# A change to a kernel

A Trainium2 kernel in raw Bass. Each change is traced through the code before it is run; then its result is given, and at the end why.

## The inputs

From the reference program:

~~~python
kernel_name = 'mk_adaln_d1_jaxref_r8_900f2b'
~~~

The reference program's inputs, by name, type and shape:

~~~text
L0_attn_x: float32 [8, 512, 128]
L0_attn_W_in: float32 [384, 128]
L0_attn_W_zxbcdt: float32 [772, 128]
L0_attn_conv_w: float32 [512, 4]
L0_attn_conv_b: float32 [512]
L0_attn_dt_bias: float32 [4]
L0_attn_A_log: float32 [4]
L0_attn_D_param: float32 [4]
L0_attn_norm_pre_w: float32 [128]
L0_attn_norm_gated_w: float32 [256]
L0_attn_W_out: float32 [128, 256]
L0_ffn_w_router: float32 [128, 8]
L0_ffn_w1: float32 [8, 128, 512]
L0_ffn_b1: float32 [8, 512]
L0_ffn_w2: float32 [8, 512, 128]
L0_ffn_b2: float32 [8, 128]
L0_c: float32 [8, 128]
L0_wmod: float32 [128, 768]
~~~

## The kernel

This version passes the check below. Parts that the changes do not touch are left out, as marked.

~~~python
import numpy as np
import concourse.bass as bass
from concourse import mybir
from contextlib import ExitStack
P = 128
F32 = mybir.dt.float32
ALU = mybir.AluOpType
ACT = mybir.ActivationFunctionType
AX = mybir.AxisListType.X
EPS = 1e-5
BIG = 1.0e30
def wait(eng, sem, value):
    if isinstance(value, int) and value <= 0:
        return
    eng.wait_ge(sem, value)
# ... lines 16 to 22 left out
def inside(i, n):
    return not isinstance(i, int) or 0 <= i < n
def build(nc, x, W_in, W_z, conv_w, conv_b, dt_bias, A_log, D_param, norm_pre_w, norm_gated_w, W_out,
          w_router, w1, b1, w2, b2, c_in, wmod, consts, out):
    NB, T, D = x.shape
    NC = T // P
    NT = NB * NC
    NX = norm_gated_w.shape[0] // P
    DI = NX * P
    NH = A_log.shape[0]
    HD = DI // NH
    NBLK = NX + 2
    KC = conv_w.shape[1]
    NE, _, HID = w1.shape
    NK = HID // P
    ZB, XB0, DT0 = 0, DI, DI + NBLK * P
    assert D == P and T == 512
    with ExitStack() as ctx:
        def sb(name, shape, dt=F32):
            return ctx.enter_context(nc.sbuf_tensor(name, shape, dt))
        def pb(name, shape, dt=F32):
            return ctx.enter_context(nc.psum_tensor(name, shape, dt))
        def sem(name):
            return ctx.enter_context(nc.semaphore(name))
        x_sb = sb("x_sb", [P, NB, NC, P])
        qT = sb("qT", [P, NB, T])
        hT = sb("hT", [P, NB, T])
        w1_sb = sb("w1_sb", [P, NE, HID])
        w2_sb = sb("w2_sb", [P, NE, NK, P])
        cst = sb("cst", [P, 3 * P + 2 * T])
        ident, triS, triI = cst[:, 0:P], cst[:, P:2 * P], cst[:, 2 * P:3 * P]
        ropeC, ropeS = cst[:, 3 * P:3 * P + T], cst[:, 3 * P + T:3 * P + 2 * T]
        ones = sb("ones", [P, P])
        eps = sb("eps", [P, 1])
        rows = sb("rows", [64, P])
        NR = NE * NK + NBLK + NX + 1 + NB
        R_B1, R_CB, R_NG, R_NP, R_C = 0, NE * NK, NE * NK + NBLK, NE * NK + NBLK + NX, NE * NK + NBLK + NX + 1
        cols = sb("cols", [P, NR])
        small = sb("small", [1, 3 * NH])
        hb = sb("hb", [P, 3 * NH])
        negA = sb("negA", [P, NH])
# ... lines 64 to 74 stand in the diff
        cwh = sb("cwh", [P, NBLK, KC])
        cbh = sb("cbh", [P, NBLK])
        siluc = sb("siluc", [P, 3, NB])
        mod = sb("mod", [P, 6, NB])
        gsign = sb("gsign", [P, 2, NB])
        gabs = sb("gabs", [P, 2, NB])
        gad = sb("gad", [P, NB, P])
        gbd = sb("gbd", [P, P])
        woB = sb("woB", [P, NB, NX, P])
        gbB = sb("gbB", [P, NB, P])
        st6 = sb("st6", [P, NT, 6])
        mv = sb("mv", [P, 4, NT])
        lnv = sb("lnv", [P, NT])
        rstd = sb("rstd", [P, NT])
        dtT = sb("dtT", [NH, T])
        dtr = sb("dtr", [P, NT, NH])
        dts = sb("dts", [P, 6, NT * NH])
        dt_ = sb("dt_", [P, NT, NH])
        dtA = sb("dtA", [P, NT, NH])
        dec = sb("dec", [P, 3, NT * NH])
        dtdec = sb("dtdec", [P, NT, NH])
        big = sb("big", [P, 8, T])
# ... lines 97 to 108 stand in the diff
        xD = sb("xD", [P, 2, DI])
        zth = sb("zth", [P, 2, DI])
        zs = sb("zs", [P, 2, DI])
        yo = sb("yo", [P, DI])
        yd = sb("yd", [P, DI])
# ... lines 114 to 120 stand in the diff
        ms = sb("ms", [P, 2, 1])
        rg = sb("rg", [P, 2, 1])
        nhalf = sb("nhalf", [P, 1])
        xo = sb("xo", [P, P])
        lgT = sb("lgT", [NE, T])
        lg = sb("lg", [P, NT, NE])
        rt = xbcT[:, 0, :, :].rearrange("p k (a n) -> p (k a) n", n=NT * NE)
        r1 = sb("r1", [P, 6, NT])
        wexp = sb("wexp", [P, NT, NE])
        desc = sb("desc", [P, NE])
        bank = [pb(f"bank{i}", [P, 512]) for i in range(8)]
        s_cst, s_wts, s_x, s_moe = sem("constants_loaded"), sem("weights_loaded"), [sem(f"x_loaded_{b}") for b in range(NB)], sem("moe_weights_loaded")
        s_one, s_pre, s_prd, s_pra = sem("memsets_done"), sem("prep_pe"), sem("prep_dve"), sem("prep_act")
        s_gd, s_gm, s_ge = sem("gate_diag"), sem("gate_mm"), sem("gate_evac")
        s_ag = sem("stats_batch")
        s_st, s_stc, s_rs, s_rl2 = sem("stats_part"), sem("stats_done"), sem("rstd_ready"), sem("rstd_step")
        a_xh, a_T, a_ev, a_q, a_qr = sem("a_normalised"), sem("a_transposed"), sem("a_modulated"), sem("a_q"), sem("a_q_rot")
        a_t1, a_t2, a_rp, a_sq, a_n = sem("a_t1"), sem("a_t2"), sem("a_roped"), sem("a_squared"), sem("a_meansq")
        a_ln, a_ex, a_h = sem("a_ln"), sem("a_rms"), sem("a_h")
        a_d, a_de, a_dT, a_dc = sem("a_dt"), sem("a_dt_evac"), sem("a_dt_T"), sem("a_dt_done")
        s_da, s_dv, s_dp = sem("dt_act"), sem("dt_dve"), sem("dt_pe")
        s_hq = [sem("hq_even"), sem("hq_odd")]
        b_cv, b_acc, b_tap, b_tp, b_cth, b_cs = (sem("b_conv_proj"), sem("b_conv_first"), sem("b_conv_tap"),
# ... lines 144 to 149 stand in the diff
        b_ms, b_rg, b_yT, b_yTe, b_O, b_xo, b_x2 = (sem("b_ms"), sem("b_rg"), sem("b_yT"), sem("b_yT_evac"), sem("b_out"),
                                                    sem("b_xo"), sem("b_x2"))
        c_xh, c_T, c_ev, c_lg, c_le, c_lT, c_lc = (sem("c_normalised"), sem("c_transposed"), sem("c_modulated"), sem("c_logits"),
                                                   sem("c_logits_evac"), sem("c_logits_T"), sem("c_logits_done"))
        s_rt, s_ra = sem("routing_dve"), sem("routing_act")
        s_rt2, d_t = sem("dve_chain"), sem("d_gated")
        h_bank = [0, 1, 2, 5]
# ... lines 157 to 180 stand in the diff
        def _(sp):
            for dst, src in ((cst[:, :], consts), (rows[R_B1:R_CB, :], b1.rearrange("e (k p) -> (e k) p", p=P)),
                             (rows[R_CB:R_NG, :], conv_b.rearrange("(k p) -> k p", p=P)),
                             (rows[R_NG:R_NP, :], norm_gated_w.rearrange("(k p) -> k p", p=P)),
                             (rows[R_NP:R_C, :], norm_pre_w.rearrange("(k p) -> k p", p=P)),
                             (rows[R_C:NR, :], c_in)):
                sp.dma_start(dst, src).then_inc(s_cst, 16)
            for b in range(NB):
# ... lines 189 to 199 stand in the diff
                for par in range(2):
                    fetch(2 * j + par, par)
            with sp.Fori(0, NB) as b:
                sp.wait_ge(d_x, b + 1)
                sp.dma_start(out[bass.ds(b, 1), :, :].rearrange("b (c p) d -> p (b c) d", p=P),
                             x_sb[:, bass.ds(b, 1), :, :].rearrange("p b c d -> p (b c) d")).then_inc(d_st, 16)
            sp.wait_ge(d_st, 16 * NB)
        @block.scalar
        def _(act):
            for dst, src in ((win[:, :], W_in[0:P, :]),
                             (wmod_sb[:, :], wmod), (small[:, 0:NH], dt_bias.rearrange("(a h) -> a h", a=1)),
# ... lines 211 to 216 left out
                act.dma_start(dst, src).then_inc(s_wts, 16)
# ... lines 218 to 221 left out
            nc.scalar.activation(siluc[:, 0, :], cols[:, R_C:NR], ACT.Exp, scale=-1.0).then_inc(s_pra, 1)
            act.wait_ge(s_prd, 2)
            nc.scalar.activation(negA[:, :], hb[:, NH:2 * NH], ACT.Exp).then_inc(s_pra, 1)
            def gates(b):
# ... lines 226 to 229 left out
                nc.scalar.activation(gbB[:, bass.ds(b, 1), :].rearrange("p b d -> p (b d)"), bank[5][:, NX * P:(NX + 1) * P],
                                     ACT.Copy).then_inc(s_ge, 1)
# ... lines 232 to 235 left out
            nc.scalar.activation(lnv[:, :], mv[:, 1, :], ACT.Ln, bias=eps[:, 0:1]).then_inc(s_rl2, 1)
            act.wait_ge(s_rl2, 1)
            nc.scalar.activation(rstd[:, :], lnv[:, :], ACT.Exp, scale=-0.5).then_inc(s_rs, 1)
            def phase_a(s):
                if inside(s, NB):
                    act.wait_ge(a_T, s + 1)
                    wait(act, a_qr, s)
                    nc.scalar.activation(xnT, bank[0][:, :], ACT.Identity, scale=mod[:, 1, bass.ds(s, 1)],
                                         bias=mod[:, 0, bass.ds(s, 1)]).then_inc(a_ev, 1)
# ... lines 245 to 249 left out
                if inside(s - 3, NB):
                    act.wait_ge(a_n, s - 2)
                    wait(act, a_h, s - 3)
                    nc.scalar.activation(rb, bank[3][:, :], ACT.Ln, scale=1.0 / P, bias=eps[:, 0:1]).then_inc(a_ln, 1)
                    act.wait_ge(a_ln, s - 2)
                    nc.scalar.activation(rb, rb, ACT.Exp, scale=-0.5).then_inc(a_ex, 1)
                if inside(s - 4, NB):
                    act.wait_ge(a_d, s - 3)
                    wait(act, a_dT, s - 4)
                    nc.scalar.activation(dtT[:, :], bank[4][0:NH, :], ACT.Copy).then_inc(a_de, 1)
            slots(act, NB, 4, phase_a)
            act.wait_ge(s_dv, 2)
            nc.scalar.activation(dts[:, 2, :], dts[:, 1, :], ACT.Exp, scale=-1.0).then_inc(s_da, 1)
            act.wait_ge(s_dv, 3)
            nc.scalar.activation(dts[:, 4, :], dts[:, 3, :], ACT.Ln).then_inc(s_da, 1)
# ... lines 265 to 309 stand in the diff
            act.wait_ge(s_rl2, 2)
            nc.scalar.activation(rstd[:, :], lnv[:, :], ACT.Exp, scale=-0.5).then_inc(s_rs, 1)
            def phase_c(s):
                if inside(s, NB):
                    act.wait_ge(c_T, s + 1)
                    nc.scalar.activation(hT[:, bass.ds(s, 1), :].rearrange("p b t -> p (b t)"), bank[0][:, :], ACT.Identity,
                                         scale=mod[:, 4, bass.ds(s, 1)], bias=mod[:, 3, bass.ds(s, 1)]).then_inc(c_ev, 1)
                if inside(s - 1, NB):
                    act.wait_ge(c_lg, s)
                    wait(act, c_lT, s - 1)
                    nc.scalar.activation(lgT[:, :], bank[1][0:NE, :], ACT.Copy).then_inc(c_le, 1)
            slots(act, NB, 2, phase_c)
            act.wait_ge(s_rt, 2)
            nc.scalar.activation(rt[:, 2, :], rt[:, 1, :], ACT.Exp).then_inc(s_ra, 1)
            act.preload_act_table(ACT.Gelu_apprx_tanh)
            def gelus(b, first):
                for e in range(NE):
                    for k in range(NK):
# ... lines 328 to 330 left out
                        nc.scalar.activation(big[:, NK * (e % 2) + k, :], bank[h_bank[k]][:, :], ACT.Gelu_apprx_tanh,
                                             bias=cols[:, R_B1 + NK * e + k:R_B1 + NK * e + k + 1]).then_inc(d_g, 1)
# ... lines 333 to 336 left out
        def _(pool):
            nc.gpsimd.memset(ones[:, :], 1.0)
            nc.gpsimd.memset(nhalf[:, :], -0.5)
            for e in range(NE):
                nc.gpsimd.memset(desc[:, e:e + 1], float(NE - e))
            nc.gpsimd.memset(eps[:, :], EPS).then_inc(s_one, 1)
            def phase_a(s):
                if inside(s - 1, NB):
                    pool.wait_ge(a_t2, s)
                    nc.gpsimd.tensor_tensor(qT[:, bass.ds(s - 1, 1), :].rearrange("p b t -> p (b t)"), t1, t2, ALU.add
                                            ).then_inc(a_rp, 1)
                if inside(s - 3, NB):
                    pool.wait_ge(a_ex, s - 2)
                    nc.gpsimd.tensor_tensor(hT[:, bass.ds(s - 3, 1), :].rearrange("p b t -> p (b t)"),
                                            qT[:, bass.ds(s - 3, 1), :].rearrange("p b t -> p (b t)"), rb, ALU.mult
                                            ).then_inc(a_h, 1)
# ... lines 353 to 399 stand in the diff
            nc.vector.tensor_copy(cols[:, :], bank[0][:, 0:NR]).then_inc(s_prd, 1)
            dve.wait_ge(s_pre, 2)
            nc.vector.tensor_copy(hb[:, :], bank[1][:, 0:3 * NH]).then_inc(s_prd, 1)
            dve.wait_ge(s_prd, 2)
            dve.wait_ge(s_wts, 16 * 11)
            dve.wait_ge(s_pra, 2)
            nc.vector.tensor_scalar(negA[:, :], negA[:, :], -1.0, None, ALU.mult)
            nc.vector.tensor_scalar(cwh[:, :, :], cw[:, :, :], 0.5, None, ALU.mult)
            nc.vector.tensor_scalar(cbh[:, :], cols[:, R_CB:R_NG], 0.5, None, ALU.mult)
            nc.vector.tensor_scalar(siluc[:, 1, :], siluc[:, 0, :], 1.0, None, ALU.add).then_inc(s_prd, 1)
# ... lines 410 to 423 left out
            nc.vector.tensor_scalar(wzT[:, 4 * P:DT0 + NH], bank[4][:, 0:DT0 + NH - 4 * P], npw, None, ALU.mult).then_inc(s_prd, 1)
# ... lines 425 to 433 left out
            nc.vector.tensor_scalar(gsign[:, :, :], gsign[:, :, :], -1.0, None, ALU.add).then_inc(s_prd, 1)
# ... lines 435 to 437 left out
            for j in (1, 4):
                nc.vector.tensor_scalar(mod[:, j, :], mod[:, j, :], 1.0, None, ALU.add).then_inc(s_prd, 1)
# ... lines 440 to 448 left out
            def stats(b):
                for c in range(NC):
                    ins = nc.vector.bn_stats(st6[:, bass.ds(NC * b + c, 1), :].rearrange("p a m -> p (a m)"),
# ... lines 452 to 471 left out
            def normalise(b):
                for c in range(NC):
                    ins = nc.vector.tensor_scalar(xh[:, c * P:(c + 1) * P],
# ... lines 475 to 479 left out
            def phase_a(s):
# ... lines 481 to 489 left out
                if inside(s - 5, NB):
                    dve.wait_ge(a_dT, s - 4)
                    nc.vector.tensor_copy(dtr[:, bass.ds(NC * (s - 5), NC), :].rearrange("p c h -> p (c h)"),
                                          bank[5][:, 0:NC * NH]).then_inc(a_dc, 1)
# ... lines 494 to 496 left out
            nc.vector.tensor_tensor(v.rearrange("p (a h) -> p a h", h=NH), dtr[:, :, :],
                                    hb[:, 0:NH].unsqueeze(1).broadcast_to([P, NT, NH]), ALU.add).then_inc(s_dv, 1)
# ... lines 499 to 501 left out
            nc.vector.tensor_scalar(w, u, 1.0, None, ALU.add).then_inc(s_dv, 1)
            chain = [0]
            def link(ins):
                chain[0] += 1
                ins.then_inc(s_rt2, 1)
# ... lines 507 to 509 left out
            link(nc.vector.tensor_scalar(tmp, tmp, -1.0, 0.5, ALU.mult, ALU.add))
            link(nc.vector.tensor_tensor(tmp, tmp, u, ALU.mult))
            link(nc.vector.tensor_scalar(tmp, tmp, -1.0, 1.0, ALU.mult, ALU.add))
# ... lines 513 to 516 left out
            link(nc.vector.tensor_tensor(tmp, tmp, lw, ALU.add))
            dtf = dt_[:, :, :].rearrange("p a h -> p (a h)")
            link(nc.vector.scalar_tensor_tensor(out=dtf, in0=v, scalar=0.0, in1=tmp, op0=ALU.max, op1=ALU.add))
            nc.vector.tensor_tensor(dtA[:, :, :], dt_[:, :, :], negA[:, :].unsqueeze(1).broadcast_to([P, NT, NH]),
                                    ALU.mult).then_inc(s_dv, 1)
            dve.wait_ge(s_da, 3)
# ... lines 523 to 604 stand in the diff
            mean_var(2)
            dve.wait_ge(s_rs, 2)
            def phase_c(s):
                if inside(s, NB):
                    wait(dve, c_T, s)
                    normalise(s).then_inc(c_xh, 1)
                if inside(s - 2, NB):
                    dve.wait_ge(c_lT, s - 1)
                    nc.vector.tensor_copy(lg[:, bass.ds(NC * (s - 2), NC), :].rearrange("p c e -> p (c e)"),
                                          bank[2][:, 0:NC * NE]).then_inc(c_lc, 1)
# ... lines 615 to 642 left out
            def combine(b):
                for e in range(NE):
                    dve.wait_ge(d_o, NE * b + e + 1)
                    wait(dve, d_ac, NE * b + e)
                    for c in range(NC):
                        a, o = accm[:, c * P:(c + 1) * P], bank[3 + e % 2][:, c * P:(c + 1) * P]
                        w = wexp[:, bass.ds(NC * b + c, 1), e]
                        if e == 0:
                            ins = nc.vector.tensor_scalar(a, o, w, None, ALU.mult)
                        else:
                            ins = nc.vector.scalar_tensor_tensor(out=a, in0=o, scalar=w, in1=a, op0=ALU.mult, op1=ALU.add)
# ... lines 654 to 659 left out
                xr = x_sb[:, bass.ds(b, 1), :, :].rearrange("p b c d -> p (b c) d")
# ... lines 661 to 665 left out
        def _(pe):
# ... lines 667 to 676 left out
            for j in range(6):
                mm = nc.tensor.matmul(bank[1][:, 64 + j * NB:64 + (j + 1) * NB], wmod_sb[:, j * P:(j + 1) * P], siluc[:, 1, :],
                                      start=True, stop=True)
            mm.then_inc(s_pre, 1)
            def gates(b):
# ... lines 682 to 686 left out
                nc.tensor.matmul(bank[5][:, NX * P:(NX + 1) * P], ones[:, :], gbd[:, :], start=True, stop=True).then_inc(s_gm, 1)
# ... lines 688 to 691 left out
            def phase_a(s):
                if inside(s, NB):
                    pe.wait_ge(a_xh, s + 1)
                    wait(pe, a_ev, s)
                    for c in range(NC):
                        mm = nc.tensor.transpose(bank[0][:, c * P:(c + 1) * P], xh[:, c * P:(c + 1) * P], ident)
                    mm.then_inc(a_T, 1)
# ... lines 699 to 714 left out
                if inside(s - 5, NB):
                    pe.wait_ge(a_de, s - 4)
                    wait(pe, a_dc, s - 5)
                    for c in range(NC):
                        mm = nc.tensor.matmul(bank[5][:, c * NH:(c + 1) * NH], dtT[:, c * P:(c + 1) * P], ident[0:NH, 0:NH],
                                              start=True, stop=True)
                    mm.then_inc(a_dT, 1)
            pe.wait_ge(s_ge, NB)
            slots(pe, NB, 5, phase_a)
            pe.wait_ge(s_dv, 4)
            dA = dtA[:, :, :].rearrange("p a h -> p (a h)")
# ... lines 726 to 794 stand in the diff
                    wait(pe, c_ev, s)
                    for c in range(NC):
                        mm = nc.tensor.transpose(bank[0][:, c * P:(c + 1) * P], xh[:, c * P:(c + 1) * P], ident)
                    mm.then_inc(c_T, 1)
                if inside(s - 1, NB):
                    pe.wait_ge(c_ev, s)
                    wait(pe, c_le, s - 1)
                    nc.tensor.matmul(bank[1][0:NE, :], wr_sb[:, :], hT[:, bass.ds(s - 1, 1), :].rearrange("p b t -> p (b t)"),
                                     start=True, stop=True).then_inc(c_lg, 1)
                if inside(s - 2, NB):
                    pe.wait_ge(c_le, s - 1)
                    wait(pe, c_lc, s - 2)
                    for c in range(NC):
                        mm = nc.tensor.matmul(bank[2][:, c * NE:(c + 1) * NE], lgT[:, c * P:(c + 1) * P], ident[0:NE, 0:NE],
                                              start=True, stop=True)
                    mm.then_inc(c_lT, 1)
# ... lines 811 to 818 left out
            def down(b, e):
                wait(pe, d_ac, NE * b + e - 1)
                pe.wait_ge(d_g, NE * NK * b + NK * (e + 1))
                for c in range(NC):
                    o = bank[3 + e % 2][:, c * P:(c + 1) * P]
                    nc.tensor.matmul(o, ones[0:1, :], b2_row[:, e, :], start=True, stop=False)
                    for k in range(NK):
                        mm = nc.tensor.matmul(o, big[:, NK * (e % 2) + k, c * P:(c + 1) * P], w2_sb[:, e, k, :],
                                              start=False, stop=(k == NK - 1))
                mm.then_inc(d_o, 1)
# ... lines 829 to 862 left out
~~~

## The check

Each version is built for the chip and then run in the instruction-level simulator with its race detector on. The run must end, and the outputs must be finite and agree with the reference within bounds. A version can fail by a data race, a semaphore race, a deadlock, NaN or inf, wrong values, a read of memory that it has not written, or a refusal by the build. The simulator fills memory that was never written with NaN and refuses most reads of bytes that still belong to an earlier tile. The race detector takes semaphore waits and drains, with what follows from them, as order. Queue order serves between TensorE's matmuls and transposes, except in the row-tile case below; on another engine it does not order a compute instruction's write after an earlier compute instruction's read, whatever the distance. It also counts as data races, when nothing orders them, two engines on one PSUM bank and 32-partition quadrant, reads included; two matmuls from different row tiles of one tiling mode into one bank and quadrant; and two Pool instructions in which different Q7 cores both read or both write the same 16 partitions, the cores being counted from each operand's start partition. A wait on an engine's compute instruction covers its earlier compute instructions. Most reads of SBUF or PSUM bytes last written under another tensor's name are refused, padding included.

## Change 1, to the kernel above

~~~diff
--- before.py
+++ after.py
@@ -64,11 +64,9 @@
         win = sb("win", [P, P])
         wqT = sb("wqT", [P, P])
         wqrT = sb("wqrT", [P, P])
-        wz_nat = sb("wz_nat", [P, NX + NBLK, P])
         wdt_nat = sb("wdt_nat", [NH, P])
         wzT = sb("wzT", [P, DT0 + NH])
         wout_nat = sb("wout_nat", [P, DI])
-        wmod_sb = sb("wmod_sb", [P, 6 * P])
         wr_sb = sb("wr_sb", [P, NE])
         b2_row = sb("b2_row", [1, NE, P])
         cw = sb("cw", [P, NBLK, KC])
@@ -97,12 +95,14 @@
         xh, xnT, t1, t2, sq, rb = (big[:, i, :] for i in range(6))
         hq = sb("hq", [P, 2, 2, T])
         xbcT = sb("xbcT", [P, 2, NBLK, T])
-        acc = [big[:, 0, :], big[:, 1, :]]
-        cth = [big[:, 2, :], big[:, 3, :]]
+        wz_nat = xbcT[:, 0, 0:2, :].rearrange("p k (a d) -> p (k a) d", d=P)[:, 0:NX + NBLK, :]
+        wmod_sb = xbcT[:, 1, 0:2, :].rearrange("p k t -> p (k t)")[:, 0:6 * P]
+        acc = [big[:, j, :] for j in range(4)]
+        cth = [sb("cth_a", [P, T])[:, :], sb("cth_b", [P, T])[:, :]]
         rhsL = [big[:, 4, :], big[:, 5, :]]
         E4 = [big[:, 6, :], big[:, 7, :]]
         M4 = [sb("M4a", [P, NH * P]), sb("M4b", [P, NH * P])]
-        xB = sb("xB", [P, 2, DI + P])
+        xB = sb("xB", [P, NC, DI + P])
         Gm = sb("Gm", [P, P])
         xdt = sb("xdt", [P, 2, DI])
         xdec = sb("xdec", [P, 2, DI])
@@ -114,7 +114,7 @@
         ys = sb("ys", [P, DI])
         yz = sb("yz", [P, 2, DI])
         junk = sb("junk", [P, DI])
-        ynT = sb("ynT", [P, DI])
+        ynT = sb("ynT", [P, 2, DI])
         state = sb("state", [P, 2, DI])
         sdec = sb("sdec", [P, DI])
         ss = sb("ss", [P, 2, 1])
@@ -144,6 +144,7 @@
                                                  sem("b_conv_sum"), sem("b_conv_tanh"), sem("b_conv_out"))
         b_T, b_Te, b_rl, b_L, b_E, b_z, b_th, b_zs = (sem("b_T"), sem("b_T_evac"), sem("b_rhsL"), sem("b_L"), sem("b_E"),
                                                       sem("b_z"), sem("b_z_tanh"), sem("b_zs"))
+        b_St = sem("b_St")
         b_GS, b_Gm, b_M, b_xdt, b_xdec, b_xD = (sem("b_GS"), sem("b_Gm"), sem("b_M"), sem("b_xdt"), sem("b_xdec"), sem("b_xD"))
         b_sd, b_S, b_Y, b_yo, b_yd, b_ys, b_yz, b_ss = (sem("b_sdec"), sem("b_state"), sem("b_Y"), sem("b_yo"), sem("b_yd"),
                                                         sem("b_ysum"), sem("b_yz"), sem("b_ss"))
@@ -157,24 +158,34 @@
         d_h, d_g, d_o, d_ac, d_x, d_st = (sem("d_hidden"), sem("d_gelu"), sem("d_out"), sem("d_acc"),
                                                             sem("d_x"), sem("d_stored"))
         block = ctx.enter_context(nc.Block())
-        def program_b(step):
-            for j in range(NBLK):
-                step(None, None, None, (0, 0), j, (0, 0, j))
-            def batch(b, par, last):
+        LAG_Y, LAG_T, LAG_O = 2, 3, 4
+        CONV0, CONV1, CONV2 = -6, -5, -4
+        def at(b, par, c, lag):
+            db, cc = (c - lag) // NC, (c - lag) % NC
+            b2 = b + db
+            if not inside(b2, NB):
+                return None
+            return NC * b2 + cc, b2, (par + db) % 2, cc
+        def run_b(slot):
+            def batch(b, par):
                 for c in range(NC):
-                    k = NC * b + c
-                    step(k, k - 1 if inside(k - 1, NT) else None, k - 2 if inside(k - 2, NT) else None,
-                         (b, par), c, None if last else (b + 1, 1 - par, c))
-            batch(0, 0, False)
-            return batch
-        def run_b(eng, step):
-            batch = program_b(step)
-            with eng.Fori(0, NB // 2 - 1) as j:
-                batch(2 * j + 1, 1, False)
-                batch(2 * j + 2, 0, False)
-            batch(NB - 1, 1, True)
-            step(None, NT - 1, NT - 2, (NB, 0), 0, None)
-            step(None, None, NT - 1, (NB, 0), 1, None)
+                    slot(b, par, c)
+            for c in (NC - 2, NC - 1):
+                slot(-2, 0, c)
+            for b in (-1, 0, 1):
+                batch(b, b % 2)
+            yield batch
+            for b in range(NB - 2, NB + 1):
+                batch(b, b % 2)
+        def phase_b(eng, slot):
+            for batch in run_b(slot):
+                with eng.Fori(1, NB // 2 - 1) as j:
+                    batch(2 * j, 0)
+                    batch(2 * j + 1, 1)
+        def by_head(ap):
+            return ap.rearrange("p (h q) -> p h q", h=NH)
+        def per_head(ap, n):
+            return ap.unsqueeze(2).broadcast_to([P, NH, n])
         def tokens(ap, b):
             return ap[:, bass.ds(b, 1), :].rearrange("p b t -> p (b t)")
         @block.sync
@@ -189,11 +200,10 @@
                 sp.dma_start(x_sb[:, b, :, :], x[b, :, :].rearrange("(c p) d -> p c d", p=P)).then_inc(s_x[b], 16)
             sp.wait_ge(a_h, NB)
             def fetch(b, par):
+                wait(sp, b_z, NC * (b - 1))
                 wait(sp, b_O, NC * (b - 1))
-                wait(sp, b_z, NC * (b - 1))
                 for i, src in enumerate((hT, qT)):
-                    sp.dma_start(hq[:, par, i, :], src[:, bass.ds(b, 1), :].rearrange("p b t -> p (b t)")
-                                 ).then_inc(s_hq[par], 16)
+                    sp.dma_start(hq[:, par, i, :], tokens(src, b)).then_inc(s_hq[par], 16)
             for par in range(2):
                 fetch(par, par)
             with sp.Fori(1, NB // 2) as j:
@@ -265,45 +275,41 @@
             act.wait_ge(s_dp, 1)
             nc.scalar.activation(dec[:, :, :].rearrange("p a n -> p (a n)"), bank[5][:, 0:3 * NT * NH], ACT.Exp).then_inc(s_da, 1)
             act.preload_act_table_set("exp_and_others")
-            def conv_block(b, par, j):
-                n = NBLK * b + j
-                act.wait_ge(b_cv, n + 1)
-                wait(act, b_cs, n - 1)
-                nc.scalar.activation(acc[j % 2], bank[j % 2][:, :], ACT.Identity, scale=cwh[:, j, KC - 1:KC],
-                                     bias=cbh[:, j:j + 1]).then_inc(b_acc, 1)
-            def conv_tanh(b, par, j):
-                n = NBLK * b + j
-                act.wait_ge(b_tp, n + 1)
-                wait(act, b_cs, n - 1)
-                nc.scalar.activation(cth[j % 2], acc[j % 2], ACT.Tanh).then_inc(b_cth, 1)
-            def step(k, kq, r, bp, c, conv):
-                if r is not None:
-                    act.wait_ge(b_yT, r + 1)
-                    wait(act, b_O, r)
-                    nc.scalar.activation(ynT[:, :], bank[6][:, 0:DI], ACT.Copy).then_inc(b_yTe, 1)
-                if k is not None:
+            def slot(b, par, c):
+                if i := at(b, par, c, 0):
+                    k, _, _, cc = i
                     act.wait_ge(b_T, k + 1)
-                    wait(act, b_Y, k - 1)
-                    wait(act, b_xD, k - 1)
-                    wait(act, b_GS, k)
-                    nc.scalar.activation(xB[:, c % 2, :], bank[2][:, 0:DI + P], ACT.Copy).then_inc(b_Te, 1)
+                    wait(act, b_xD, k - 3)
+                    wait(act, b_St, k - 3)
+                    nc.scalar.activation(xB[:, cc, :], bank[2][:, 0:DI + P], ACT.Copy).then_inc(b_Te, 1)
+                if i := at(b, par, c, LAG_T):
+                    k, _, _, cc = i
+                    act.wait_ge(b_yT, k + 1)
+                    wait(act, b_O, k - 1)
+                    nc.scalar.activation(ynT[:, cc % 2, :], bank[6][:, 0:DI], ACT.Copy).then_inc(b_yTe, 1)
+                    wait(act, b_ms, k - 1)
+                    nc.scalar.activation(junk[:, :], yz[:, cc % 2, :], ACT.Square, scale=float(DI) ** -0.5,
+                                         accum_out=ss[:, cc % 2, :]).then_inc(b_ss, 1)
+                if i := at(b, par, c, 0):
+                    k, _, _, cc = i
                     act.wait_ge(b_L, k + 1)
                     wait(act, b_M, k - 1)
-                    nc.scalar.activation(E4[c % 2], bank[3][:, :], ACT.Exp).then_inc(b_E, 1)
+                    nc.scalar.activation(E4[cc % 2], bank[3][:, :], ACT.Exp).then_inc(b_E, 1)
                     act.wait_ge(b_z, k + 1)
                     wait(act, b_zs, k - 1)
-                    nc.scalar.activation(zth[:, c % 2, :], bank[4][:, 0:DI], ACT.Tanh).then_inc(b_th, 1)
-                if conv is not None:
-                    conv_block(*conv)
-                if kq is not None:
-                    act.wait_ge(b_yz, kq + 1)
-                    wait(act, b_ss, kq)
-                    wait(act, b_ms, kq - 1)
-                    nc.scalar.activation(junk[:, :], yz[:, (c + 1) % 2, :], ACT.Square, scale=float(DI) ** -0.5,
-                                         accum_out=ss[:, (c + 1) % 2, :]).then_inc(b_ss, 1)
-                if conv is not None:
-                    conv_tanh(*conv)
-            run_b(act, step)
+                    nc.scalar.activation(zth[:, cc % 2, :], bank[4][:, 0:DI], ACT.Tanh).then_inc(b_th, 1)
+                if i := at(b, par, c, CONV0):
+                    n, _, _, j = i
+                    act.wait_ge(b_cv, n + 1)
+                    wait(act, b_cs, n - 3)
+                    nc.scalar.activation(acc[j], bank[j % 2][:, :], ACT.Identity, scale=cwh[:, j, KC - 1:KC],
+                                         bias=cbh[:, j:j + 1]).then_inc(b_acc, 1)
+                if i := at(b, par, c, CONV1):
+                    n, _, _, j = i
+                    act.wait_ge(b_tp, n + 1)
+                    wait(act, b_cs, n - 1)
+                    nc.scalar.activation(cth[j % 2], acc[j], ACT.Tanh).then_inc(b_cth, 1)
+            phase_b(act, slot)
             act.preload_act_table_set("natural_log_exp_and_others")
             act.wait_ge(s_stc, 2)
             nc.scalar.activation(lnv[:, :], mv[:, 1, :], ACT.Ln, bias=eps[:, 0:1]).then_inc(s_rl2, 1)
@@ -353,47 +359,50 @@
             slots(pool, NB, 3, phase_a)
             pool.wait_ge(s_dv, 6)
             pool.wait_ge(s_prd, 3)
-            def step(k, kq, r, bp, c, conv):
-                par = c % 2
-                if k is not None:
+            def slot(b, par, c):
+                if i := at(b, par, c, 0):
+                    k, _, _, cc = i
                     wait(pool, b_L, k - 1)
-                    nc.gpsimd.tensor_tensor(rhsL[par].rearrange("p (h l) -> p h l", h=NH),
-                                            triI.unsqueeze(1).broadcast_to([P, NH, P]),
-                                            dtA[:, bass.ds(k, 1), :].rearrange("p a h -> p (a h)").unsqueeze(2)
-                                            .broadcast_to([P, NH, P]), ALU.mult).then_inc(b_rl, 1)
-                if kq is not None and c != 0:
-                    if c != 1:
-                        pool.wait_ge(b_S, bp[0] * (NC - 1) + c - 1)
-                        nc.gpsimd.tensor_tensor(
-                            sdec[:, :].rearrange("p (h q) -> p h q", h=NH),
-                            state[:, c % 2, :].rearrange("p (h q) -> p h q", h=NH),
-                            dec[:, 2, bass.ds(NH * kq, NH)].unsqueeze(2).broadcast_to([P, NH, HD]), ALU.mult
-                        ).then_inc(b_sd, 1)
-                if k is not None:
-                    xv = xB[:, par, 0:DI].rearrange("p (h q) -> p h q", h=NH)
+                    nc.gpsimd.tensor_tensor(by_head(rhsL[cc % 2]), triI.unsqueeze(1).broadcast_to([P, NH, P]),
+                                            per_head(dtA[:, bass.ds(k, 1), :].rearrange("p a h -> p (a h)"), P),
+                                            ALU.mult).then_inc(b_rl, 1)
+                if i := at(b, par, c, 1):
+                    k, kb, _, cc = i
+                    xv = by_head(xB[:, cc, 0:DI])
                     pool.wait_ge(b_Te, k + 1)
-                    if c != NC - 1:
-                        wait(pool, b_GS, k)
-                        nc.gpsimd.tensor_tensor(xdec[:, par, :].rearrange("p (h q) -> p h q", h=NH), xv,
-                                                dtdec[:, bass.ds(k, 1), :].rearrange("p a h -> p (a h)").unsqueeze(2)
-                                                .broadcast_to([P, NH, HD]), ALU.mult).then_inc(b_xdec, 1)
+                    wait(pool, b_Y, k - 1)
+                    nc.gpsimd.tensor_tensor(by_head(xdt[:, cc % 2, :]), xv,
+                                            per_head(dt_[:, bass.ds(k, 1), :].rearrange("p a h -> p (a h)"), HD),
+                                            ALU.mult).then_inc(b_xdt, 1)
+                    if cc != NC - 1:
+                        wait(pool, b_St, k - 1)
+                        nc.gpsimd.tensor_tensor(by_head(xdec[:, cc % 2, :]), xv,
+                                                per_head(dtdec[:, bass.ds(k, 1), :].rearrange("p a h -> p (a h)"), HD),
+                                                ALU.mult).then_inc(b_xdec, 1)
                     wait(pool, b_yd, k - 1)
-                    nc.gpsimd.tensor_tensor(xD[:, par, :].rearrange("p (h q) -> p h q", h=NH), xv,
-                                            hb[:, 2 * NH:3 * NH].unsqueeze(2).broadcast_to([P, NH, HD]), ALU.mult
+                    nc.gpsimd.tensor_tensor(by_head(xD[:, cc % 2, :]), xv, per_head(hb[:, 2 * NH:3 * NH], HD), ALU.mult
                                             ).then_inc(b_xD, 1)
-                if kq is not None:
-                    pool.wait_ge(b_yd, kq + 1)
-                    wait(pool, b_yz, kq)
+                if i := at(b, par, c, LAG_Y):
+                    k, kb, _, cc = i
+                    if cc in (1, 2):
+                        pool.wait_ge(b_S, (NC - 1) * kb + cc)
+                        nc.gpsimd.tensor_tensor(by_head(sdec[:, :]), by_head(state[:, (cc + 1) % 2, :]),
+                                                per_head(dec[:, 2, bass.ds(NH * k, NH)], HD), ALU.mult).then_inc(b_sd, 1)
+                if i := at(b, par, c, LAG_T):
+                    k, _, _, cc = i
+                    q = cc % 2
+                    pool.wait_ge(b_ss, k + 1)
+                    wait(pool, b_rg, k - 1)
+                    nc.gpsimd.tensor_tensor(ms[:, q, :], ss[:, q, :], eps[:, :], ALU.add).then_inc(b_ms, 1)
+                    pool.wait_ge(b_ms, k + 1)
+                    wait(pool, b_xo, k - 1)
+                    nc.gpsimd.tensor_tensor(rg[:, q, :], ms[:, q, :], nhalf[:, :], ALU.pow).then_inc(b_rg, 1)
+                if i := at(b, par, c, LAG_Y):
+                    k, _, _, cc = i
+                    pool.wait_ge(b_yd, k + 1)
+                    wait(pool, b_yz, k)
                     nc.gpsimd.tensor_tensor(ys[:, :], yo[:, :], yd[:, :], ALU.add).then_inc(b_ys, 1)
-                if r is not None:
-                    q = c % 2
-                    pool.wait_ge(b_ss, r + 1)
-                    wait(pool, b_rg, r - 1)
-                    nc.gpsimd.tensor_tensor(ms[:, q, :], ss[:, q, :], eps[:, :], ALU.add).then_inc(b_ms, 1)
-                    pool.wait_ge(b_ms, r + 1)
-                    wait(pool, b_xo, r - 1)
-                    nc.gpsimd.tensor_tensor(rg[:, q, :], ms[:, q, :], nhalf[:, :], ALU.pow).then_inc(b_rg, 1)
-            run_b(pool, step)
+            phase_b(pool, slot)
         @block.vector
         def _(dve):
             dve.wait_ge(s_pre, 1)
@@ -523,82 +532,77 @@
             nc.vector.tensor_tensor(dtdec[:, :, :].rearrange("p a h -> p (a h)"), dtf, dec[:, 0, :], ALU.mult).then_inc(s_dv, 1)
             dve.wait_ge(s_dv, 5)
             nc.vector.memset(state[:, :, :], 0.0).then_inc(s_dv, 1)
-            def conv_taps(b, par, j):
-                n = NBLK * b + j
-                dve.wait_ge(b_acc, n + 1)
-                for i in range(1, KC):
-                    ins = nc.vector.scalar_tensor_tensor(out=acc[j % 2][:, i:T], in0=bank[j % 2][:, 0:T - i],
-                                                         scalar=cwh[:, j, KC - 1 - i:KC - i], in1=acc[j % 2][:, i:T],
-                                                         op0=ALU.mult, op1=ALU.add)
-                    if i < KC - 1:
-                        ins.then_inc(b_tap, 1)
-                        dve.wait_ge(b_tap, (KC - 2) * n + i)
-                ins.then_inc(b_tp, 1)
-            def conv_silu(b, par, j):
-                n = NBLK * b + j
-                dve.wait_ge(b_cth, n + 1)
-                if j < NX + 1:
-                    wait(dve, b_T, NC * (b - 1))
-                wait(dve, b_GS, NC * (b - 1))
-                wait(dve, b_Y, NC * (b - 1))
-                nc.vector.scalar_tensor_tensor(out=xbcT[:, par, j, :], in0=cth[j % 2], scalar=1.0, in1=acc[j % 2],
-                                               op0=ALU.add, op1=ALU.mult).then_inc(b_cs, 1)
-            def heads(ap):
-                return ap.rearrange("p (h q) -> p h q", h=NH)
-            def step(k, kq, r, bp, c, conv):
-                par, qar = c % 2, (c + 1) % 2
-                if k is not None:
-                    dve.wait_ge(b_Te, k + 1)
-                    wait(dve, b_Y, k - 1)
-                    nc.vector.tensor_tensor(heads(xdt[:, par, :]), heads(xB[:, par, 0:DI]),
-                                            dt_[:, bass.ds(k, 1), :].rearrange("p a h -> p (a h)").unsqueeze(2)
-                                            .broadcast_to([P, NH, HD]), ALU.mult).then_inc(b_xdt, 1)
-                if conv is not None:
-                    conv_taps(*conv)
-                if k is not None:
+            def slot(b, par, c):
+                if i := at(b, par, c, CONV2):
+                    n, bw, wpar, j = i
+                    dve.wait_ge(b_cth, n + 1)
+                    wait(dve, b_T if j < NX else b_GS, NC * (bw - 1))
+                    if j == NX + 1:
+                        wait(dve, b_Y, NC * (bw - 1))
+                    nc.vector.scalar_tensor_tensor(out=xbcT[:, wpar, j, :], in0=cth[j % 2], scalar=1.0, in1=acc[j],
+                                                   op0=ALU.add, op1=ALU.mult).then_inc(b_cs, 1)
+                if i := at(b, par, c, 1):
+                    k, _, _, cc = i
                     dve.wait_ge(b_GS, k + 1)
                     nc.vector.tensor_tensor(Gm[:, :], bank[5][:, 0:P], triI, ALU.mult).then_inc(b_Gm, 1)
-                if kq is not None:
-                    dve.wait_ge(b_Y, kq + 1)
-                    if c != 1:
-                        nc.vector.tensor_tensor(heads(yo[:, :]), heads(bank[7][:, DI:2 * DI]),
-                                                dec[:, 1, bass.ds(NH * kq, NH)].unsqueeze(2).broadcast_to([P, NH, HD]),
-                                                ALU.mult)
+                if i := at(b, par, c, 1):
+                    k, _, _, cc = i
+                    q = cc % 2
+                    dve.wait_ge(b_th, k + 1)
+                    wait(dve, b_yz, k - 1)
+                    nc.vector.scalar_tensor_tensor(out=zs[:, q, :], in0=zth[:, q, :], scalar=1.0, in1=bank[4][:, 0:DI],
+                                                   op0=ALU.add, op1=ALU.mult).then_inc(b_zs, 1)
+                    dve.wait_ge(b_E, k + 1)
+                    dve.wait_ge(b_Gm, k + 1)
+                    wait(dve, b_Y, k - 1)
+                    nc.vector.tensor_tensor(by_head(M4[q][:, :]), by_head(E4[q]),
+                                            Gm[:, :].unsqueeze(1).broadcast_to([P, NH, P]), ALU.mult).then_inc(b_M, 1)
+                if i := at(b, par, c, LAG_Y):
+                    k, kb, _, cc = i
+                    dve.wait_ge(b_Y, k + 1)
+                    wait(dve, b_ys, k)
+                    if cc:
+                        nc.vector.tensor_tensor(by_head(yo[:, :]), by_head(bank[7][:, DI:2 * DI]),
+                                                per_head(dec[:, 1, bass.ds(NH * k, NH)], HD), ALU.mult)
                     else:
                         nc.vector.memset(yo[:, :], 0.0)
-                    dve.wait_ge(b_xD, kq + 1)
-                    nc.vector.tensor_tensor(yd[:, :], bank[7][:, 0:DI], xD[:, qar, :], ALU.add).then_inc(b_yd, 1)
-                    if c == 1:
+                    dve.wait_ge(b_xD, k + 1)
+                    nc.vector.tensor_tensor(yd[:, :], bank[7][:, 0:DI], xD[:, cc % 2, :], ALU.add).then_inc(b_yd, 1)
+                    if cc != NC - 1:
+                        dve.wait_ge(b_St, k + 1)
+                    if cc == 0:
                         nc.vector.tensor_copy(state[:, 0, :], bank[5][:, P:P + DI]).then_inc(b_S, 1)
-                    elif c != 0:
-                        dve.wait_ge(b_sd, (NC - 2) * bp[0] + c - 1)
-                        nc.vector.tensor_tensor(state[:, (c + 1) % 2, :], sdec[:, :], bank[5][:, P:P + DI],
-                                                ALU.add).then_inc(b_S, 1)
-                if k is not None:
-                    dve.wait_ge(b_E, k + 1)
-                    dve.wait_ge(b_Gm, k + 1)
-                    nc.vector.tensor_tensor(M4[par][:, :].rearrange("p (h l) -> p h l", h=NH),
-                                            E4[par].rearrange("p (h l) -> p h l", h=NH),
-                                            Gm[:, :].unsqueeze(1).broadcast_to([P, NH, P]), ALU.mult).then_inc(b_M, 1)
-                    dve.wait_ge(b_th, k + 1)
-                    nc.vector.scalar_tensor_tensor(out=zs[:, par, :], in0=zth[:, par, :], scalar=1.0, in1=bank[4][:, 0:DI],
-                                                   op0=ALU.add, op1=ALU.mult).then_inc(b_zs, 1)
-                if kq is not None:
-                    dve.wait_ge(b_ys, kq + 1)
-                    dve.wait_ge(b_zs, kq + 1)
-                    wait(dve, b_yT, kq - 1)
-                    nc.vector.tensor_tensor(yz[:, qar, :], ys[:, :], zs[:, qar, :], ALU.mult).then_inc(b_yz, 1)
-                if conv is not None:
-                    conv_silu(*conv)
-                if r is not None:
-                    dve.wait_ge(b_O, r + 1)
-                    dve.wait_ge(b_rg, r + 1)
-                    xr = x_sb[:, :, :, :].rearrange("p b c d -> p (b c) d")[:, bass.ds(r, 1), :].rearrange("p a d -> p (a d)")
-                    nc.vector.scalar_tensor_tensor(out=xo[:, :], in0=bank[6][:, 2 * P:3 * P], scalar=rg[:, par, 0:1], in1=xr,
-                                                   op0=ALU.mult, op1=ALU.add).then_inc(b_xo, 1)
-                    dve.wait_ge(b_xo, r + 1)
+                    elif cc != NC - 1:
+                        dve.wait_ge(b_sd, (NC - 2) * kb + cc)
+                        nc.vector.tensor_tensor(state[:, cc % 2, :], sdec[:, :], bank[5][:, P:P + DI], ALU.add).then_inc(b_S, 1)
+                if i := at(b, par, c, CONV1):
+                    n, _, _, j = i
+                    dve.wait_ge(b_acc, n + 1)
+                    for t in range(1, KC):
+                        ins = nc.vector.scalar_tensor_tensor(out=acc[j][:, t:T], in0=bank[j % 2][:, 0:T - t],
+                                                             scalar=cwh[:, j, KC - 1 - t:KC - t], in1=acc[j][:, t:T],
+                                                             op0=ALU.mult, op1=ALU.add)
+                        if t < KC - 1:
+                            ins.then_inc(b_tap, 1)
+                            dve.wait_ge(b_tap, (KC - 2) * n + t)
+                    ins.then_inc(b_tp, 1)
+                if i := at(b, par, c, LAG_Y):
+                    k, _, _, cc = i
+                    q = cc % 2
+                    dve.wait_ge(b_ys, k + 1)
+                    wait(dve, b_yT, k - 1)
+                    wait(dve, b_ss, k - 1)
+                    nc.vector.tensor_tensor(yz[:, q, :], ys[:, :], zs[:, q, :], ALU.mult).then_inc(b_yz, 1)
+                if i := at(b, par, c, LAG_O):
+                    k, _, _, cc = i
+                    dve.wait_ge(b_O, k + 1)
+                    dve.wait_ge(b_rg, k + 1)
+                    xr = x_sb[:, :, :, :].rearrange("p b c d -> p (b c) d")[:, bass.ds(k, 1), :].rearrange("p a d -> p (a d)")
+                    nc.vector.scalar_tensor_tensor(out=xo[:, :], in0=bank[6][:, 2 * P:3 * P], scalar=rg[:, cc % 2, 0:1],
+                                                   in1=xr, op0=ALU.mult, op1=ALU.add).then_inc(b_xo, 1)
+                    dve.wait_ge(b_xo, k + 1)
                     nc.vector.tensor_tensor(xr, xo[:, :], bank[6][:, 3 * P:4 * P], ALU.add).then_inc(b_x2, 1)
-            run_b(dve, step)
+            phase_b(dve, slot)
             dve.wait_ge(b_x2, NT)
             with dve.Fori(0, NB) as b:
                 stats(b)
@@ -726,69 +730,77 @@
             for i, m in enumerate((triS, triI, ones[:, :])):
                 mm = nc.tensor.matmul(bank[5][:, i * NT * NH:(i + 1) * NT * NH], m, dA, start=True, stop=True)
             mm.then_inc(s_dp, 1)
-            def step(k, kq, r, bp, c, conv):
-                par, qar = c % 2, (c + 1) % 2
-                if r is not None:
-                    pe.wait_ge(b_yz, r + 1)
-                    wait(pe, b_x2, r)
-                    for i in range(NX):
-                        mm = nc.tensor.transpose(bank[6][:, i * P:(i + 1) * P], yz[:, par, i * P:(i + 1) * P], ident)
-                    mm.then_inc(b_yT, 1)
-                if k is not None:
-                    b, bpar = bp
-                    tok = slice(c * P, (c + 1) * P)
-                    if c == 0:
-                        pe.wait_ge(b_cs, NBLK * (b + 1))
-                        pe.wait_ge(s_hq[bpar], 16 * b + 32 - 16 * bpar)
+            def slot(b, par, c):
+                if i := at(b, par, c, LAG_Y):
+                    k, kb, kpar, cc = i
+                    q = cc % 2
+                    pe.wait_ge(b_M, k + 1)
+                    pe.wait_ge(b_xdt, k + 1)
+                    wait(pe, b_yd, k)
+                    for h in range(NH):
+                        mm = nc.tensor.matmul(bank[7][:, h * HD:(h + 1) * HD], M4[q][:, h * P:(h + 1) * P],
+                                              xdt[:, q, h * HD:(h + 1) * HD], start=True, stop=True)
+                    if cc:
+                        pe.wait_ge(b_S, (NC - 1) * kb + cc)
+                        mm = nc.tensor.matmul(bank[7][:, DI:2 * DI], xbcT[:, kpar, NX + 1, cc * P:(cc + 1) * P],
+                                              state[:, (cc + 1) % 2, :], start=True, stop=True)
+                    mm.then_inc(b_Y, 1)
+                    wait(pe, b_Gm, k + 1)
+                    wait(pe, b_S, (NC - 1) * kb + cc)
+                    if cc != NC - 1:
+                        pe.wait_ge(b_xdec, (NC - 1) * kb + cc + 1)
+                        mm = nc.tensor.matmul(bank[5][:, P:P + DI], xB[:, cc, DI:DI + P], xdec[:, q, :], start=True, stop=True)
+                        mm.then_inc(b_St, 1)
+                    else:
+                        pe.sem_inc(b_St, 1)
+                if i := at(b, par, c, 1):
+                    k, kb, kpar, cc = i
+                    wait(pe, b_Gm, k)
+                    tok = slice(cc * P, (cc + 1) * P)
+                    nc.tensor.matmul(bank[5][:, 0:P], xbcT[:, kpar, NX, tok], xbcT[:, kpar, NX + 1, tok],
+                                     start=True, stop=True).then_inc(b_GS, 1)
+                if i := at(b, par, c, 0):
+                    k, kb, kpar, cc = i
+                    tok = slice(cc * P, (cc + 1) * P)
+                    if cc == 0:
+                        pe.wait_ge(b_cs, NBLK * (kb + 1))
                     wait(pe, b_Te, k)
                     for i in range(NX + 1):
-                        mm = nc.tensor.transpose(bank[2][:, i * P:(i + 1) * P], xbcT[:, bpar, i, tok], ident)
+                        mm = nc.tensor.transpose(bank[2][:, i * P:(i + 1) * P], xbcT[:, kpar, i, tok], ident)
                     mm.then_inc(b_T, 1)
+                if i := at(b, par, c, LAG_T):
+                    k, _, _, cc = i
+                    pe.wait_ge(b_yz, k + 1)
+                    wait(pe, b_x2, k - 1)
+                    for i in range(NX):
+                        mm = nc.tensor.transpose(bank[6][:, i * P:(i + 1) * P], yz[:, cc % 2, i * P:(i + 1) * P], ident)
+                    mm.then_inc(b_yT, 1)
+                if i := at(b, par, c, 0):
+                    k, kb, kpar, cc = i
+                    tok = slice(cc * P, (cc + 1) * P)
                     pe.wait_ge(b_rl, k + 1)
                     wait(pe, b_E, k)
-                    nc.tensor.matmul(bank[3][:, :], triS, rhsL[par], start=True, stop=True).then_inc(b_L, 1)
+                    nc.tensor.matmul(bank[3][:, :], triS, rhsL[cc % 2], start=True, stop=True).then_inc(b_L, 1)
+                    if cc == 0:
+                        pe.wait_ge(s_hq[kpar], 16 * kb + 32 - 16 * kpar)
                     wait(pe, b_zs, k)
-                    nc.tensor.matmul(bank[4][:, 0:DI], hq[:, bpar, 0, tok], wzT[:, 0:DI], start=True, stop=True).then_inc(b_z, 1)
-                if conv is not None:
-                    cb, _, j = conv
-                    wait(pe, b_tp, NBLK * cb + j - 1)
-                    nc.tensor.matmul(bank[j % 2][:, :], wzT[:, XB0 + j * P:XB0 + (j + 1) * P],
-                                     hT[:, bass.ds(cb, 1), :].rearrange("p b t -> p (b t)"), start=True, stop=True
-                                     ).then_inc(b_cv, 1)
-                if kq is not None:
-                    pe.wait_ge(b_M, kq + 1)
-                    pe.wait_ge(b_xdt, kq + 1)
-                    wait(pe, b_yd, kq)
-                    for h in range(NH):
-                        mm = nc.tensor.matmul(bank[7][:, h * HD:(h + 1) * HD], M4[qar][:, h * P:(h + 1) * P],
-                                              xdt[:, qar, h * HD:(h + 1) * HD], start=True, stop=True)
-                    if c != 1:
-                        qb, qbpar, cc = (bp[0], bp[1], c - 1) if c else (bp[0] - 1, 1 - bp[1], NC - 1)
-                        pe.wait_ge(b_S, (NC - 1) * qb + cc)
-                        mm = nc.tensor.matmul(bank[7][:, DI:2 * DI], xbcT[:, qbpar, NX + 1, cc * P:(cc + 1) * P],
-                                              state[:, (cc + 1) % 2, :], start=True, stop=True)
-                    mm.then_inc(b_Y, 1)
-                if k is not None:
-                    wait(pe, b_Gm, k)
-                    wait(pe, b_S, (NC - 1) * bp[0] + max(c - 1, 0))
-                    if c != 0:
-                        pe.wait_ge(b_xdec, (NC - 1) * bp[0] + c)
-                        nc.tensor.matmul(bank[5][:, P:P + DI], xB[:, qar, DI:DI + P], xdec[:, qar, :], start=True, stop=True)
-                    b, bpar = bp
-                    nc.tensor.matmul(bank[5][:, 0:P], xbcT[:, bpar, NX, tok], xbcT[:, bpar, NX + 1, tok],
-                                     start=True, stop=True).then_inc(b_GS, 1)
-                if r is not None:
-                    rb_, rc = (bp[0], c - 2) if c >= 2 else (bp[0] - 1, NC - 2 + c)
-                    rpar = bp[1] if c >= 2 else 1 - bp[1]
-                    pe.wait_ge(b_yTe, r + 1)
+                    nc.tensor.matmul(bank[4][:, 0:DI], hq[:, kpar, 0, tok], wzT[:, 0:DI], start=True, stop=True).then_inc(b_z, 1)
+                if i := at(b, par, c, CONV0):
+                    n, nb, _, j = i
+                    wait(pe, b_tp, n - 1)
+                    nc.tensor.matmul(bank[j % 2][:, :], wzT[:, XB0 + j * P:XB0 + (j + 1) * P], tokens(hT, nb),
+                                     start=True, stop=True).then_inc(b_cv, 1)
+                if i := at(b, par, c, LAG_O):
+                    k, kb, kpar, cc = i
+                    nxt = at(b, par, c, LAG_T)
+                    pe.wait_ge(b_yTe, k + 2 if nxt else k + 1)
                     for i in range(NX):
-                        nc.tensor.matmul(bank[6][:, 2 * P:3 * P], ynT[:, i * P:(i + 1) * P],
-                                         woB[:, bass.ds(rb_, 1), i, :].rearrange("p b d -> p (b d)"),
+                        nc.tensor.matmul(bank[6][:, 2 * P:3 * P], ynT[:, cc % 2, i * P:(i + 1) * P],
+                                         woB[:, bass.ds(kb, 1), i, :].rearrange("p b d -> p (b d)"),
                                          start=(i == 0), stop=(i == NX - 1))
-                    nc.tensor.matmul(bank[6][:, 3 * P:4 * P], hq[:, rpar, 1, rc * P:(rc + 1) * P],
-                                     gad[:, bass.ds(rb_, 1), :].rearrange("p b d -> p (b d)"), start=True, stop=True
-                                     ).then_inc(b_O, 1)
-            run_b(pe, step)
+                    nc.tensor.matmul(bank[6][:, 3 * P:4 * P], hq[:, kpar, 1, cc * P:(cc + 1) * P], tokens(gad, kb),
+                                     start=True, stop=True).then_inc(b_O, 1)
+            phase_b(pe, slot)
             def phase_c(s):
                 if inside(s, NB):
                     pe.wait_ge(c_xh, s + 1)
~~~

### Trace

1. Hunks in order.
- Tensors: `wz_nat` and `wmod_sb` become views of `xbcT`. `acc` becomes four slots, `big[:, 0..3]`. `cth` gets its own two tensors. `xB` gets NC slots and `ynT` two.
- Semaphores: `b_St` is new.
- Schedule: `at`, `run_b` and `phase_b` replace the old step program. The lags are Y 2, T 3, O 4 and the convs -6, -5, -4.
- sync: `fetch` swaps its two waits.
- scalar: copy to `xB` (bank 2), `ynT` (bank 6), Square to `junk`, E4 (bank 3), `zth` (bank 4), conv (banks 0 and 1), tanh.
- gpsimd: `rhsL`, `xdt` (moved here), `xdec`, `xD`, `sdec`, `ms`, `rg`, `ys`.
- vector: conv silu, `Gm`, `zs`, `M4`, `yo`/`yd`, `state`, taps, `yz`, `xo` and the final add.
- tensor: Y (bank 7), state (bank 5, `b_St`), GS (bank 5), T, yT (bank 6), L, z, conv, O (bank 6).

2. Shapes. `norm_gated_w` has 256 elements and T = 512, so DI = 256 and NX = 2, giving NBLK = 4, and NC = 4. `wz_nat` takes 6 of the 8 blocks in `xbcT[:, 0, 0:2, :]`, and `wmod_sb` takes 768 of 1024 columns. Both are written and read as `xbcT`, and the silu overwrite comes long after the prep that the vector engine waits on. Per partition 6144 bytes go; 4096 + 3072 + 1024 = 8192 come. The growth is 2 KiB.

3. Slot numbering. Let s = 4b + c. Chunk k runs its lag-0 work at slot k, Y at k+2, T at k+3, O at k+4. Conv block n runs at n-6, n-5, n-4. First slot: (-2, c=2) with -6 gives db = 8//4 = 2, so batch 0, cc 0. The Fori covers b = 2..NB-3, where b+2 reaches at most NB-1. Last slot: (NB, c=3) with lag 4 gives db = -1, cc 3, so k = NT-1. All chunks are covered once.

4. Bank 5: can the state read of k=s-2 meet GS(s-1), issued right after the state matmul? In vector order `dve.wait_ge(b_GS, k + 1)` for `Gm`(s-1) stands before the state read in the same slot, so GS has finished. The next state matmul follows `wait(pe, b_Gm, k + 1)` and `wait(pe, b_S, (NC - 1) * kb + cc)`. With cc = 3 there is no matmul, yet both waits still precede GS. That orders bank 5.

5. `pe.sem_inc(b_St, 1)` is a sequencer increment, which is no completion signal by the Trainium skill's PSUM page. At cc = 3 the sequencer has already waited for `b_S` = 3kb+3, and the vector engine produced that after waiting for the cc = 2 matmul. Every earlier `b_St` increment has therefore landed. The gpsimd wait `b_St` >= k-1 for `xdec` relies on nothing newer.

6. `state`, `sdec`: S(0) writes slot 0, S(1) slot 1, S(2) slot 0. Reads at cc = 1, 2, 3 take slots 0, 1, 0. Counts are 3 per batch for `b_S` and 2 for `b_sd` (2kb+1, 2kb+2). S(2) over slot 0 follows Y(1) by `b_Y` and both `sdec` reads by `b_sd`.

7. `Gm` is single. Does `Gm`(k) overwrite it while M(k-1) still reads? It waits for GS(k), which sits behind Y(k-1) and its `pe.wait_ge(b_M, k + 1)`, value k. Covered.

8. `junk`: the old `wait(act, b_ss, kq)` is gone. Square(k) waits for yT(k), hence `yz`(k), hence `ys`(k). In gpsimd slot k+2 the `ms`(k-1) step, with `pool.wait_ge(b_ss, k + 1)` at value k, comes before `ys`(k). Square(k-1) has therefore finished. The removed `b_zs` wait before `yz` is covered the same way, through `b_yd` and `ys`.

9. Other rings.
- `xB` slot cc was last read by k-4: `b_xD` and `b_St` >= k-3 cover it.
- `E4`, `M4`, `xdt`, `xD`, `zth`, `ss`, `ms`, `rg`, `ynT` have two slots, with waits of k-1 for the reader at k-2.
- `acc[j]` waits `b_cs` >= n-3, and `cth` waits n-1.
- `xbcT` blocks 0 and 1 have only T as reader; block 2 has T and GS; block 3 has GS and Y. The three waits in the silu step match those.
- Taps count 2n + t on `b_tap`, right for KC = 4 and of the same form in general.

10. Deadlock: in slot s the engines wait mostly for slot s-1 work. Same-slot edges run PE Y -> vector yd, PE T -> ACT copy -> PE yT -> Square -> gpsimd `ms` -> `ys` -> vector `yz`, and ACT yTe -> PE O -> vector add. `b_zs` >= s for z(s) comes from the early part of vector slot s. No cycle appears.

11. Bank 6, middle trip. Slot k+4 on PE: yT(k+1) first waits `wait(pe, b_x2, k - 1)`, with its own index k+1, so value k: the add for k-1 is done. Then `pe.wait_ge(b_yTe, k + 2 if nxt else k + 1)` makes ACT finish reading yT(k+1), and O(k) writes 2P:4P. O(k) has no `b_x2` wait of its own; it rests on the yT in its slot. The same wait orders the single `xo`.

12. Bank 6, last trips. Slot NT+2 (NB, c=2): yT(NT-1) waits `b_x2` >= NT-2, meaning the add for NT-3. ACT copies, O(NT-2) runs, and the vector engine starts reading bank 6 at 2P:3P for `xo` and 3P:4P for the final add of NT-2. Slot NT+3 (NB, c=3): lag 3 gives db = 0, b2 = NB, so `at` returns None; there is no yT. `nxt` is None, so O(NT-1) waits only `b_yTe` >= NT, already met before O(NT-2).

13. Can another wait in PE slot NT+3 save it? Y would be chunk NT+1, GS NT+2, T and L NT+3; the conv is beyond the range too. All are None. No PE wait after O(NT-2) depends on `b_x2` = NT-1 or `b_xo`. The old code put `wait(pe, b_x2, r)` before each chunk's transposes, covering the last as well.

14. So O(NT-1) writes bank 6 columns 2P:4P, all quadrants, unordered with the vector reads of O(NT-2) in exactly those columns. The PSUM page names this pair a collision, and the bytes overlap too. `xo`(NT-1) against the earlier read of `xo` loses its order by the same gap.

15. `fetch` still waits for both `b_z` and `b_O` at 4(b-1). O(4b-5) runs at slot 4b-1, before z(4b) needs the data, so the swap is harmless.

16. Ranking: the steady state closes everywhere traced. The drain slot leaves a tensor-engine write and vector reads of bank 6 unordered whatever the timing, and a detector working from waits should report it. Wrong values for chunk NT-2 could follow, but the race is met first. Lesser doubts are whether `sem_inc` exists under that name, and the space total.

Verdict before the run: it fails with a data race (chance of passing: 5 in 100).

### Result

The version failed with a data race.

~~~text
PsumBankConflict: PSUM bank conflict (core 0): DVE READ(bank6) and the earlier PE WRITE(bank6) both use PSUM bank 6, partitions 0-31, and nothing orders them: the earlier instruction is PE instruction #697 and engine DVE is only synchronized with PE instructions through #696.
Prior Instruction I-4881 :  PE Matmult wait:S[b_yT_evac]>=32 out=[dt.float32@bank6_set+256:[[512, 128], [1, 128]]] in=[dt.float32@woB_set+1792:[[2048, 128], [1, 128]], dt.float32@ynT_set+256:[[512, 128], [1, 128]]] start_tensor_calc=True stop_tensor_calc=False tile_size=(128, 128) tile_position=(0, 0) 
Current Instruction I-3163 : DVE TensorScalarPtr wait:S[b_rg]>=31 out=[dt.float32@xo_set:[[128, 128], [1, 128]]] in=[dt.float32@bank6_set+256:[[512, 128], [1, 128]], dt.float32@rg_set:[[2, 128], [1, 1]], dt.float32@x_sb_set+3840:[[4096, 128], [1, 128]]] op0=AluOpType.mult reverse0=False op1=AluOpType.add reverse1=False apply_transpose=False is_tensor_scalar_addr=False is_scalar_tensor_tensor=True is_tensor_tensor_scan=False negate_second_output=False  update:S[b_xo]++1
~~~

## Trying a fix

Steps 12 to 14 found this fault. `b_rg` >= 31 marks DVE as the `xo` read of chunk 30; `b_yT_evac` >= 32 marks PE instruction #697 as the first output matmul of chunk 31, NT - 1 for NT = 32. That group needs its own wait for `b_x2` >= k.

~~~diff
--- before.py
+++ after.py
@@ -794,4 +794,5 @@
                     k, kb, kpar, cc = i
                     nxt = at(b, par, c, LAG_T)
+                    wait(pe, b_x2, k)
                     pe.wait_ge(b_yTe, k + 2 if nxt else k + 1)
                     for i in range(NX):
~~~

The output matmuls of chunk 31 now follow `b_x2` = 31, so both vector reads of bank 6 for chunk 30 are done, and the single `xo` regains its order. In earlier slots the transposes of chunk k + 1 already waited for the same count, so no new cycle arises, and at k = 0 the helper skips the wait. The reported instructions lie near the end of the phase; a hidden fault in the later phases remains the main risk, a small one. Chance of passing: 92 in 100.

The patched version passed the check.

The run passed, so the check reports no fault in the patched version; the patched version was not run on a chip. The wait for `b_yT_evac` >= 32 does not by itself mark chunk 31, since the output group of chunk 30 waits for k + 2 = 32 as well; the operands do, because `ynT_set+256` is slot 1 of `ynT` and chunk 30 reads slot 0. The patch cures the fault: `b_x2` >= 31 is real order for the last output group. It gives up only the overlap of that group with the vector reads of chunk 30. In earlier slots the wait asks for a count already reached, and the change stands whole.

## Why change 1 failed

The deciding rule is the Trainium skill's PSUM page, with the message: two engines on one bank and quadrant must be kept apart. Before the change, `wait(pe, b_x2, r)` stood ahead of every chunk's transposes, and the output matmuls came later on the same queue, the last chunk's included. That page measures such overlap as an error with mostly wrong reader data, and here the bytes are the same. On a chip the collision would be met when the two overlap in time; since the bytes are the same, chunk 30 would also get wrong values if O(31) wrote them before the vector reads (not run).

The trace in hindsight. The forecast before the run was right. Steps 12 and 13 decided it: the last slot has no transposes, and no other PE wait there depends on `b_x2`. Step 10 lists one edge that the code lacks: PE yT waits on `b_yz` and `b_x2`, not on the ACT copy to `xB`. Dropping that edge cannot create a cycle, so its conclusion stands. Step 2's claim that prep ends before the silu overwrite of the views rested on left-out lines. The patched version's pass settles the doubts on `sem_inc` and on space, and shows no fault in the rings of steps 4 to 9. The `xo` gap of step 14, a second unordered pair, was not reported by the run. The patched version lacks it, since the same `b_x2` wait precedes O(31) and so the `b_O` wait for its `xo`.

To carry over. When a software-pipelined stage drops its own wait and relies on one made by another chunk's stage in the same slot, run the drain slots where that other stage is absent and look for a wait that still frees the shared PSUM bank or buffer.
